# Macaron block: block-quantised gated feed-forward, multi-head attention, second feed-forward

A Trainium2 kernel in raw Bass, and a series of changes to it. Each change is traced through the code, then its result is given.

The kernel runs one block over 2048 tokens: a half-weighted gated feed-forward, 16-head attention in fp16 high and low parts, and a second feed-forward. For each `ffn` the vector engine normalises and quantises the rows into `t1` and `qscale`, Pool multiplies codes by scales in eight column groups, and the tensor engine, ACT and the vector engine pipeline the gate, hidden and down products over `PAIRS` = 8 steps. The attention phase projects q, k and v, splits each into high and low halves, stores them to DRAM through the sync queue, and works through the heads in pairs; the output projection then transposes `o_hi` and `o_lo` through PSUM banks 0 to 3. SBUF phases share one `arena`, and every order between engines is made by counting semaphores, many of whose waits carry an offset such as `CREDIT`.

## The inputs

The reference program's inputs, by name, type and shape:

~~~text
L0_attn_y: float32 [1, 2048, 128]
L0_attn_Wq: float32 [1024, 128]
L0_attn_bq: float32 [1024]
L0_attn_Wk: float32 [1024, 128]
L0_attn_bk: float32 [1024]
L0_attn_Wv: float32 [1024, 128]
L0_attn_bv: float32 [1024]
L0_attn_Wo: float32 [128, 1024]
L0_attn_bo: float32 [128]
L0_ffn_w_gate: float32 [352, 128]
L0_ffn_w_up: float32 [352, 128]
L0_ffn_w_down: float32 [128, 352]
~~~

## The kernel

This version passes the check below. Parts that the changes do not touch are left out, as marked.

~~~python
from contextlib import ExitStack
import math
import concourse.bass as bass
from concourse import mybir
F32, F16, BF16, I32 = mybir.dt.float32, mybir.dt.float16, mybir.dt.bfloat16, mybir.dt.int32
ALU, ACT, AX = mybir.AluOpType, mybir.ActivationFunctionType, mybir.AxisListType
P = 128
N, D = 2048, 128
H, DK = 16, 64
E = H * DK
FF = 352
QB = 16
T = N // P
PAIRS = H // 2
FC = 3
FREM = FF - 2 * P
WS = 256.0
VW = 2 * DK + 1
QW = 512
UNITS = N // QW
STEPS = T // 2
HS = UNITS * STEPS
PS = 2 * HS
LEAD = 3
VLEAD = 2
NP = 5
RING = 4
KB4 = N // QW
MXH = T * KB4
OFF = 8
PRE = 2 * OFF
LNP = math.log(256.0)
PQ = 6 * P
OB = 4
MAGIC = 1.5 * 2.0 ** 22
EPS = 1e-5
CREDIT, DMA_CREDIT, OB_CREDIT = 2, 16, 4
def macaron_kernel(nc, y, wq_t, wk_t, wv_t, wo_t, bq, bk, bv, bo, w_gate, w_up, w_down, out):
    ctx = ExitStack()
    with ctx:
        def sb(name, shape, dt):
            return ctx.enter_context(nc.sbuf_tensor(name, shape, dt))
        def sem(name):
            return ctx.enter_context(nc.semaphore(name))
        def dram(name, shape, dt):
            return nc.dram_tensor(name, shape, dt).ap()
# ... lines 47 to 71 left out
        def tiles(a, n):
            return a.rearrange("p (t c) -> p t c", t=n)
        ARENA = 183000 // 4
        arena = sb("arena", [P, ARENA], F32)
        top = {}
        def phase(name):
            top[name] = 0
            def take(n, dt=F32):
                words = n if dt == F32 else (n + 1) // 2
                a = top[name]
                top[name] += (words + 7) // 8 * 8
                assert top[name] <= ARENA, (name, top[name] * 4)
                v = arena[:, a:a + words]
                return v if dt == F32 else v.bitcast(dt)
            return take
        OUT_AREA = T * E
        def area(name, start):
            take = phase(name)
            top[name] = start
            return take
        C = area("o", 0)
        o_hi = C(T * E, F16).rearrange("p (t e) -> p t e", t=T)
        o_lo = C(T * E, F16).rearrange("p (t e) -> p t e", t=T)
        B = area("proj", 0)
# ... lines 96 to 103 left out
        C = area("att", OUT_AREA)
        qa, ka, qb, kb, mq, mk = (C(2 * N, F16) for _ in range(6))
        vs_ = C(2 * T * VW, F16)
        vs = vs_.rearrange("p (a t c) -> p a t c", a=2, t=T)
        pf_, pl_ = C(RING * 2 * QW), C(RING * 2 * QW, F16)
        oc = C(4 * VW)
        rs = C(4)
        on = C(4 * DK)
        on2 = C(4 * DK)
        ot_ = C(2 * OB * QW, F16)
        ot_hi, ot_lo = ([ot_[:, (OB * h + b) * QW:(OB * h + b + 1) * QW] for b in range(OB)] for h in range(2))
        qf = [[pf_[:, 0:N]] * 2, [pf_[:, N:2 * N], ot_.bitcast(F32)]]
        s_hi = [[a[:, s * N:(s + 1) * N] for a in (pl_, ka)] for s in range(2)]
        s_lo = [[a[:, s * N:(s + 1) * N] for a in (qa, vs_)] for s in range(2)]
        vf = [pf_[:, s * E:(s + 1) * E] for s in range(2)]
        pf = pf_.rearrange("p (r c) -> p r c", r=RING)
        pl = pl_.rearrange("p (r c) -> p r c", r=RING)
        halves = lambda a: a.rearrange("p (a n) -> p a n", a=2)
# ... lines 122 to 124 left out
        A = area("ffn", OUT_AREA)
# ... lines 126 to 128 left out
        xt = A(4 * P, F16)
        sil = A(2 * FF)
        hbuf, hm, hq = A(2 * FF), A(2 * FF), A(2 * FF)
        hs_ = A(2 * FF)
        ht = A(2 * FC * P)
        hsc = A(3 * 2 * FF // QB)
        WALL = 2 * FC * P + FF
        wraw, wdq = A(WALL), A(WALL)
        ps = ctx.enter_context(nc.psum_tensor("ps", [P, 8, 512], F32))
        x_in, w_in, p_in, o_in = sem("x_in"), sem("w_in"), sem("p_in"), sem("o_in")
        ident_ready = sem("ident_ready")
        straight = sem("straight")
        sqrt_in, sqrt_out = sem("sqrt_in"), sem("sqrt_out")
        w_quant, w_turned, w_copied = sem("w_quant"), sem("w_turned"), sem("w_copied")
        gu_hi_done, gu_lo_done, bias_done, bias_added = (
            sem("gu_hi_done"), sem("gu_lo_done"), sem("bias_done"), sem("bias_added"))
        bv_spread = sem("bv_spread")
        x_biased, wo_split = sem("x_biased"), sem("wo_split")
        x_codes, pool_chain = sem("x_codes"), sem("pool_chain")
        xs_ready, x_turned, xt_ready = sem("xs_ready"), sem("x_turned"), sem("xt_ready")
        gu_done, sil_done, mul_done = sem("gu_done"), sem("sil_done"), sem("mul_done")
        h_chain, hq_ready, h_turned, ht_ready = sem("h_chain"), sem("hq_ready"), sem("h_turned"), sem("ht_ready")
        down_done, res_done = sem("down_done"), sem("res_done")
        xnt_done, xhi_done, xlo_done = sem("xnt_done"), sem("xhi_done"), sem("xlo_done")
        wsplit = sem("wsplit")
# ... lines 154 to 172 left out
        y_half = sem("y_half")
        out_sem = sem("out_sem")
        block = ctx.enter_context(nc.Block())
        x_rows = y.rearrange("o (t p) d -> p (o t) d", p=P)
        out_rows = out.rearrange("o (t p) d -> p (o t) d", p=P)
        xflat = x[:, :, :].rearrange("p t d -> p (t d)")
        HCH = 9
        def max_work(j):
            at = 2 * (j + OFF)
            par = 1 if at < MXH else (0 if at < 2 * MXH else 1)
            return [(par, (at + i) % MXH) for i in range(2)]
        def pool_share(s, last):
            return 4 * P if last and s >= HS - OFF else PQ
        TURN = (HS - OFF, PS - OFF)
        RING0 = MXH + 1 + PRE
        RINGP = 2 * MXH + 2
        @block.sync
        def _(sp):
            sp.dma_start(x[:, :, :], x_rows).then_inc(x_in, 16)
            for c in range(2):
                sp.dma_start(tiles(wraw[:, 0:3 * P], FC)[:, c, :], w_gate[c * P:(c + 1) * P, :]).then_inc(w_in, 16)
                sp.dma_start(tiles(wraw[:, 3 * P:6 * P], FC)[:, c, :], w_up[c * P:(c + 1) * P, :]).then_inc(w_in, 16)
            sp.dma_start(wraw[0:FREM, 2 * P:3 * P], w_gate[2 * P:FF, :]).then_inc(w_in, 16)
            sp.dma_start(wraw[0:FREM, 5 * P:6 * P], w_up[2 * P:FF, :]).then_inc(w_in, 16)
            sp.dma_start(wraw[:, 6 * P:WALL], w_down).then_inc(w_in, 16)
            for i, w in enumerate((wq_t, wk_t, wv_t)):
                sp.dma_start(wf[:, i * E:(i + 1) * E], w).then_inc(p_in, 16)
            sp.dma_start(bqk[:, 0:PAIRS], bq).then_inc(p_in, 16)
            sp.dma_start(bqk[:, PAIRS:2 * PAIRS], bk).then_inc(p_in, 16)
            sp.dma_start(wo_sb[:, :, :], wo_t.rearrange("(c p) d -> p c d", p=P)).then_inc(o_in, 16)
            sp.dma_start(bo_row[:, :], bo.partition_broadcast(P)).then_inc(o_in, 16)
            sp.dma_start(bv_col[:, :], bv).then_inc(o_in, 16)
            def store_qk(i, b, row):
                for s, (hi, lo) in enumerate(((q_hi, q_lo), (k_hi, k_lo))):
                    sp.wait_ge(qk_hi[s], i + 1)
                    sp.dma_start(hi[row, :], s_hi[s][b]).then_inc(qk_out[s][b], 16)
                    sp.wait_ge(qk_lo[s], CREDIT + i + 1)
                    sp.dma_start(lo[row, :], s_lo[s][b]).then_inc(qk_out[s][b], 16)
            def load_m(row, a):
                r = bass.ds(row, DK)
                sp.dma_start(mq[0:DK, a, :], q_hi[r, :]).then_inc(m_in[a], 16)
                sp.dma_start(mq[DK:P, a, :], q_lo[r, :]).then_inc(m_in[a], 16)
                sp.dma_start(mk[0:DK, a, :], k_hi[r, :]).then_inc(m_in[a], 16)
                sp.dma_start(mk[DK:P, a, :], k_hi[r, :]).then_inc(m_in[a], 16)
            def load_set(row, a):
                r = bass.ds(row, DK)
                sp.dma_start(ka[0:DK, a, :], k_hi[r, :]).then_inc(set_in[a], 16)
                sp.dma_start(ka[DK:P, a, :], k_hi[r, :]).then_inc(set_in[a], 16)
                sp.dma_start(qa[0:DK, a, :], q_hi[r, :]).then_inc(set_in[a], 16)
                sp.dma_start(qa[DK:P, a, :], q_lo[r, :]).then_inc(set_in[a], 16)
                sp.dma_start(kb[0:DK, a, :], k_lo[r, :]).then_inc(set_in[a], 16)
                sp.dma_start(qb[0:DK, a, :], q_hi[r, :]).then_inc(set_in[a], 16)
            def load_v(n, a):
                sp.dma_start(vs[:, a, :, :], v_all[:, :, bass.ds(n, 1), :].rearrange("p t o c -> p t (o c)")
                             ).then_inc(v_in[a], 16)
            def store_mrow(a):
                sp.dma_start(qb[DK:DK + 1, a, :].rearrange("o (t p) -> o t p", t=T), mrow[:, a, :]
                             ).then_inc(mrow_in[a], 16)
# ... lines 231 to 236 left out
            with sp.Fori(0, PAIRS // 2 - 1, 1) as i:
                for b in range(2):
                    store_qk(2 * i + 2 + b, b, bass.ds(2 * P * i + (2 + b) * P, P))
            for b in range(2):
                for s in range(2):
                    sp.wait_ge(qk_out[s][b], DMA_CREDIT + 32 * PAIRS // 2)
            sp.wait_ge(pads, 2)
            load_set(0, 0)
            load_set(DK, 1)
            with sp.Fori(0, T // 4, 1) as i:
                for s in range(4):
                    sp.wait_ge(vlo_done, CREDIT + 4 * i + s + 1)
                    sp.dma_start(v_all[:, bass.ds(4 * i + s, 1), :, :].rearrange("p o h c -> p (o h c)"),
                                 v_st[s]).then_inc(v_out[s], 16)
            for s in range(4):
                sp.wait_ge(v_out[s], DMA_CREDIT + 16 * T // 4)
            load_v(0, 0)
            load_v(1, 1)
            sp.wait_ge(ring_free, CREDIT + MXH + 1)
            store_mrow(0)
            with sp.Fori(0, PAIRS - 1, 1) as p:
# ... lines 258 to 275 left out
            with sp.Fori(0, PAIRS, 1) as i:
                sp.wait_ge(res_done, CREDIT + PAIRS + i + 1)
                sp.dma_start(out_rows[:, bass.ds(2 * i, 2), :], x[:, bass.ds(2 * i, 2), :]).then_inc(out_sem, 16)
            sp.wait_ge(out_sem, 16 * PAIRS)
        @block.gpsimd
        def _(pool):
# ... lines 282 to 286 left out
            for s in (*qk_out[0], *qk_out[1], *v_out):
                pool.sem_inc(s, DMA_CREDIT)
            nc.gpsimd.memset(ident[:, :], 0.0).then_inc(ident_ready, 1)
            pool.wait_ge(ident_ready, 1)
            nc.gpsimd.affine_select(out=ident[:, :], in_=ident[:, :], compare_op=ALU.not_equal, fill=1.0, base=0,
                                    pattern=[[-1, P]], channel_multiplier=1).then_inc(ident_ready, 1)
            pool.wait_ge(ident_ready, 2)
            nc.gpsimd.tensor_copy(ident16[:, :], ident[:, :]).then_inc(ident_ready, 1)
            pool.wait_ge(o_in, 16 * 3)
            nc.gpsimd.tensor_copy(bv_wide[:, :, :], bv_col[:, :].unsqueeze(2).broadcast_to([P, PAIRS, P])
                                  ).then_inc(bv_spread, 1)
            def ffn(k):
                XB = 2 * D // QB
                for i in range(PAIRS):
                    pool.wait_ge(x_codes, 2 * k + min(i, 1) + 1)
                    n = 3 * (PAIRS * k + i)
                    cols = slice(i * 2 * D, (i + 1) * 2 * D)
                    blocks = lambda a: a.rearrange("p (b c) -> p b c", c=QB)
                    scale = qscale[:, i * XB:(i + 1) * XB].unsqueeze(2).broadcast_to([P, XB, QB])
                    nc.gpsimd.tensor_tensor(blocks(xs_hi[:, cols]), blocks(t1[:, cols]), scale, ALU.mult
                                            ).then_inc(pool_chain, 1)
                    pool.wait_ge(pool_chain, n + 1)
                    nc.gpsimd.tensor_tensor(blocks(xs), blocks(t1[:, cols]), scale, ALU.mult
                                            ).then_inc(pool_chain, 1)
                    pool.wait_ge(pool_chain, n + 2)
                    nc.gpsimd.tensor_tensor(xs_lo[:, cols], xs, xs_hi[:, cols], ALU.subtract
                                            ).then_inc(pool_chain, 1)
                    pool.wait_ge(pool_chain, n + 3)
                HB = 2 * FF // QB
                with pool.Fori(0, PAIRS, 1) as i:
                    g = PAIRS * k + i
                    pool.wait_ge(h_turned, CREDIT + g)
                    pool.wait_ge(h_chain, CREDIT + (g + 1) * HCH)
                    nc.gpsimd.tensor_tensor(hs_.rearrange("p (b c) -> p b c", c=QB),
                                            hq.rearrange("p (b c) -> p b c", c=QB),
                                            hsc[:, HB:2 * HB].unsqueeze(2).broadcast_to([P, HB, QB]), ALU.mult
                                            ).then_inc(hq_ready, 1)
            ffn(0)
            pool.wait_ge(p_in, 16 * 5)
            nc.gpsimd.tensor_scalar(wf, wf, WS, 1.0, ALU.mult, ALU.mult).then_inc(wsplit, 1)
            pool.wait_ge(wsplit, 1)
            nc.gpsimd.tensor_copy(w_hi, wf).then_inc(wsplit, 1)
            pool.wait_ge(wsplit, 2)
            nc.gpsimd.tensor_tensor(w_lo, wf, w_hi, ALU.subtract).then_inc(wsplit, 1)
            pool.wait_ge(bias_added, 1)
            nc.gpsimd.tensor_tensor(x[:, :, :], x[:, :, :], bo_all[:, :].unsqueeze(1).broadcast_to([P, T, D]), ALU.add
                                    ).then_inc(x_biased, 1)
            nc.gpsimd.tensor_scalar(wo_sb[:, :, :], wo_sb[:, :, :], WS, 1.0, ALU.mult, ALU.mult).then_inc(wo_split, 1)
            pool.wait_ge(wo_split, 1)
            nc.gpsimd.tensor_copy(wo2[:, :, 0:D], wo_sb[:, :, :]).then_inc(wo_split, 1)
            pool.wait_ge(wo_split, 2)
            nc.gpsimd.tensor_tensor(wo2[:, :, D:2 * D], wo_sb[:, :, :], wo2[:, :, 0:D], ALU.subtract
                                    ).then_inc(wo_split, 1)
            with pool.Fori(0, PAIRS // 2, 1) as i:
                for b in range(2):
                    pool.wait_ge(qk_hi[1], 2 * i + b + 1)
                    nc.gpsimd.tensor_tensor(s_lo[1][b], qf[1][b], s_hi[1][b], ALU.subtract).then_inc(qk_lo[1], 1)
            with pool.Fori(0, T // 4, 1) as i:
                for s in range(4):
                    pool.wait_ge(vhi_done, 4 * i + s + 1)
                    v3 = v_st[s].rearrange("p (h c) -> p h c", h=H)
                    nc.gpsimd.tensor_tensor(v3[:, :, 0:DK], vf[s % 2].rearrange("p (h c) -> p h c", h=H),
                                            v3[:, :, DK:2 * DK], ALU.subtract).then_inc(vlo_done, 1)
            def split(s, p, last=False):
                r, n = s % RING, pool_share(s, last)
                pool.wait_ge(exps, PS * p + s + 1)
                nc.gpsimd.tensor_tensor(pl[:, r, 0:n], pf[:, r, 0:n], pf[:, r, 0:n].bitcast(BF16)[:, 1::2],
                                        ALU.subtract).then_inc(split_p, 1)
            for s in range(LEAD):
                split(s, 0)
# ... lines 357 to 363 left out
        def _(act):
            def square_root(k):
                act.wait_ge(sqrt_in, k + 1)
                nc.scalar.activation(ln_s[:, 1, :], ln_s[:, 0, :], ACT.Sqrt).then_inc(sqrt_out, 1)
            def copy_x(g):
                act.wait_ge(x_turned, g + 1)
                act.wait_ge(gu_done, g)
                nc.scalar.activation(xt, ps[:, 0, :], ACT.Copy).then_inc(xt_ready, 1)
            def silu(g):
                act.wait_ge(gu_done, g + 1)
                act.wait_ge(mul_done, g)
                nc.scalar.activation(tiles(sil, 2), ps[:, 1:5:2, 0:FF], ACT.Silu, scale=1.0 / WS).then_inc(sil_done, 1)
            def copy_h(g):
                act.wait_ge(h_turned, CREDIT + g + 1)
                act.wait_ge(down_done, CREDIT + g)
                h4 = ht.rearrange("p (t c) -> p t c", t=2)
                nc.scalar.activation(h4[:, :, 0:2 * P], ps[:, 5:7, 0:2 * P], ACT.Copy).then_inc(ht_ready, 1)
                nc.scalar.activation(h4[0:FREM, :, 2 * P:3 * P], ps[0:FREM, 5:7, 2 * P:3 * P],
                                     ACT.Copy).then_inc(ht_ready, 1)
            def ffn(k):
                g0 = PAIRS * k
                copy_x(g0)
                silu(g0)
                copy_x(g0 + 1)
                silu(g0 + 1)
                copy_x(g0 + 2)
                with act.Fori(0, PAIRS - 3, 1) as i:
                    copy_h(g0 + i)
                    silu(g0 + i + 2)
                    copy_x(g0 + i + 3)
                for i in range(PAIRS - 3, PAIRS):
                    copy_h(g0 + i)
                    if i + 2 < PAIRS:
                        silu(g0 + i + 2)
            square_root(0)
            act.wait_ge(w_turned, 1)
            nc.scalar.activation(gu_hi[:, :, :], ps[:, 0:2, 0:FF], ACT.Copy, scale=WS).then_inc(gu_hi_done, 1)
            nc.scalar.activation(wd_t[:, 0:2, :], tiles(ps[:, 2, 0:2 * P], 2), ACT.Copy).then_inc(w_copied, 1)
            nc.scalar.activation(wd_t[0:FREM, 2, :], ps[0:FREM, 2, 2 * P:3 * P], ACT.Copy).then_inc(w_copied, 1)
            ffn(0)
            square_root(1)
            for c in range(4):
                act.wait_ge(xnt_done, c + 1)
                nc.scalar.activation(xt_hi[:, c * QW:(c + 1) * QW], ps[:, c, :], ACT.Copy).then_inc(xhi_done, 1)
            with act.Fori(0, PAIRS // 2, 1) as i:
                for b in range(2):
                    for s in range(2):
                        act.wait_ge(proj_done, 4 * i + 2 * b + s + 1)
                        act.wait_ge(qk_lo[s], CREDIT + 2 * i + b - s)
                        nc.scalar.activation(qf[s][b].rearrange("p (b c) -> p b c", b=4),
                                             ps[:, 4 * s:4 * s + 4, :], ACT.Identity, scale=1.0 / WS,
                                             bias=bqk[:, bass.ds(s * PAIRS + 2 * i + b, 1)]).then_inc(qf_done, 1)
            for s in range(2):
                act.wait_ge(qk_lo[s], CREDIT + PAIRS)
            act.wait_ge(ones_set, 4)
            with act.Fori(0, T // 4, 1) as i:
                for s in range(4):
                    act.wait_ge(vproj_done, 4 * i + s + 1)
                    act.wait_ge(vlo_done, CREDIT + 4 * i + s - 1)
                    b = s % 2
                    nc.scalar.activation(vf[b].rearrange("p (b c) -> p b c", b=2), ps[:, 2 * b:2 * b + 2, :],
                                         ACT.Copy, scale=1.0 / WS).then_inc(vf_done, 1)
                    act.wait_ge(v_out[s], DMA_CREDIT + 16 * i)
                    act.wait_ge(vf_done, CREDIT + 4 * i + s + 1)
                    nc.scalar.activation(v_st[s].rearrange("p (h c) -> p h c", h=H)[:, :, DK:2 * DK],
                                         vf[b].rearrange("p (h c) -> p h c", h=H), ACT.Copy).then_inc(vhi_done, 1)
            def exp(s, p):
                g = PS * p + s
                act.wait_ge(scores, g + 1)
                if s >= RING:
                    act.wait_ge(pv, CREDIT + g - RING + 1)
                elif not (isinstance(p, int) and p == 0):
                    act.wait_ge(pv, CREDIT + PS * p + s - RING + 1)
                nc.scalar.activation(pf[:, s % RING, :].rearrange("p (b c) -> p b c", b=2),
                                     ps[:, 2 * (s % 2):2 * (s % 2) + 2, :], ACT.Exp, scale=DK ** -0.5,
                                     bias=lnp_col[:, 0:1]).then_inc(exps, 1)
            def copy_o(u, p):
                act.wait_ge(pv, CREDIT + PS * p + (u + 1) * STEPS)
                if isinstance(p, int) and p == 0 and u == 0:
                    pass
                else:
                    act.wait_ge(post, CREDIT + NP * (2 * UNITS * p + u))
                nc.scalar.activation(oc.rearrange("p (b c) -> p b c", b=2), ps[:, 4:6, 0:2 * VW],
                                     ACT.Copy).then_inc(ocopy, 1)
            act.wait_ge(pads, 2)
            for s in range(LEAD):
                exp(s, 0)
# ... lines 451 to 460 left out
            with act.Fori(0, 2 * UNITS, 1) as g:
                for c in range(OB):
                    act.wait_ge(o_turned, OB * g + c + 1)
                    act.wait_ge(oproj, OB_CREDIT + OB * (g - 1) + c + 1)
                    nc.scalar.activation(ot_hi[c], ps[:, 2 * (c % 2), :], ACT.Copy).then_inc(othi_done, 1)
            square_root(2)
            ffn(1)
        @block.vector
        def _(dve):
            done = [0]
            def link(ins):
                done[0] += 1
                ins.then_inc(straight, 1)
                dve.wait_ge(straight, done[0])
            def loose(ins):
                done[0] += 1
                ins.then_inc(straight, 1)
            def norm_stats(some):
                for t in some:
                    loose(nc.vector.bn_stats(stats[:, t, :], x[:, t, :]))
# ... lines 481 to 491 left out
                link(nc.vector.tensor_scalar(both, both, 0.5, None, ALU.mult))
                link(nc.vector.reciprocal(rstd, both))
                for t in range(T):
                    loose(nc.vector.tensor_scalar(dst[:, t * D:(t + 1) * D], x[:, t, :], mv[:, t, 0:1],
                                                  rstd[:, t:t + 1], ALU.subtract, ALU.mult))
                dve.wait_ge(straight, done[0])
            def quantise(chain, src, codes, m, inv, scale, am, n):
                blocks = lambda a: a[:, 0:n].rearrange("p (b c) -> p b c", c=QB)
                nb = n // QB
                wide = lambda a: a[:, 0:nb].unsqueeze(2).broadcast_to([P, nb, QB])
                chain(nc.vector.tensor_reduce(am[:, 0:nb], blocks(src), AX.X, ALU.max, apply_absolute_value=True))
                chain(nc.vector.tensor_scalar(scale[:, 0:nb], am[:, 0:nb], 1.0 / 6.0, 1e-12, ALU.mult, ALU.max))
                chain(nc.vector.reciprocal(inv[:, 0:nb], scale[:, 0:nb]))
                chain(nc.vector.tensor_scalar(inv[:, 0:nb], inv[:, 0:nb], 1.0 - 2.0 ** -22, None, ALU.mult))
                chain(nc.vector.tensor_tensor(blocks(codes), blocks(src), wide(inv), ALU.mult))
                chain(nc.vector.tensor_scalar(m[:, 0:n].bitcast(I32), codes[:, 0:n].bitcast(I32), 0x7F800000, None,
                                              ALU.bitwise_and))
                chain(nc.vector.tensor_scalar(m[:, 0:n], m[:, 0:n], 1.0, MAGIC, ALU.max, ALU.mult))
                chain(nc.vector.tensor_tensor(codes[:, 0:n], codes[:, 0:n], m[:, 0:n], ALU.add))
                chain(nc.vector.tensor_tensor(codes[:, 0:n], codes[:, 0:n], m[:, 0:n], ALU.subtract))
            def wide(a, nb):
                return a.unsqueeze(2).broadcast_to([P, nb, QB])
            HB = 2 * FF // QB
            def gate(g):
                dve.wait_ge(sil_done, g + 1)
                dve.wait_ge(h_chain, CREDIT + g * HCH)
                nc.vector.scalar_tensor_tensor(out=tiles(hbuf, 2), in0=ps[:, 2:5:2, 0:FF], scalar=1.0 / WS,
                                               in1=tiles(sil, 2), op0=ALU.mult, op1=ALU.mult
                                               ).then_inc(mul_done, 1)
            def quant_h(g):
                n = [0]
                def chain(ins):
                    n[0] += 1
                    ins.then_inc(h_chain, 1)
                    dve.wait_ge(h_chain, CREDIT + g * HCH + n[0])
                    if n[0] == 1:
                        dve.wait_ge(hq_ready, CREDIT + g)
                dve.wait_ge(mul_done, g + 1)
                am, sc, iv = (hsc[:, i * HB:(i + 1) * HB] for i in range(3))
                quantise(chain, hbuf, hq, hm, iv, sc, am, 2 * FF)
                assert n[0] == HCH
            def residual(g, i):
                dve.wait_ge(down_done, CREDIT + g + 1)
                xx = x[:, bass.ds(2 * i, 2), :]
                nc.vector.scalar_tensor_tensor(out=xx, in0=tiles(ps[:, 7, 0:2 * D], 2), scalar=0.5, in1=xx,
                                               op0=ALU.mult, op1=ALU.add).then_inc(res_done, 1)
            def ffn(k):
                xb = 2 * D // QB
                quantise(link, xn, t1, t2, qinv, qscale, amax, 2 * D)
                dve.sem_inc(x_codes, 1)
                if k == 0:
                    split_weights()
                quantise(link, xn[:, 2 * D:], t1[:, 2 * D:], t2, qinv[:, xb:], qscale[:, xb:], amax[:, xb:],
                         (T - 2) * D)
                dve.sem_inc(x_codes, 1)
                g0 = PAIRS * k
                for i in range(2):
                    gate(g0 + i)
                    quant_h(g0 + i)
                with dve.Fori(0, PAIRS - 2, 1) as i:
                    gate(g0 + i + 2)
                    residual(g0 + i, i)
                    quant_h(g0 + i + 2)
                residual(g0 + PAIRS - 2, PAIRS - 2)
                residual(g0 + PAIRS - 1, PAIRS - 1)
            nc.vector.memset(lnp_col[:, :], LNP).then_inc(pads, 1)
            dve.wait_ge(x_in, 16)
            norm_stats(range(T))
# ... lines 560 to 565 left out
            nc.vector.tensor_tensor(wdq.rearrange("p (b c) -> p b c", c=QB),
                                    t1[:, 0:WALL].rearrange("p (b c) -> p b c", c=QB),
                                    wide(qscale[:, 0:nb], nb), ALU.mult).then_inc(w_quant, 1)
            dve.wait_ge(w_quant, 1)
            def split_weights():
                dve.wait_ge(gu_hi_done, 1)
                nc.vector.scalar_tensor_tensor(out=gu_lo[:, :, :], in0=ps[:, 0:2, 0:FF], scalar=WS,
                                               in1=gu_hi[:, :, :], op0=ALU.mult, op1=ALU.subtract
                                               ).then_inc(gu_lo_done, 1)
# ... lines 575 to 581 left out
            for c in range(4):
                dve.wait_ge(xhi_done, c + 1)
                nc.vector.tensor_tensor(xt_lo[:, c * QW:(c + 1) * QW], ps[:, c, :],
                                        xt_hi[:, c * QW:(c + 1) * QW], ALU.subtract).then_inc(xlo_done, 1)
            dve.wait_ge(bias_done, 1)
            nc.vector.tensor_tensor(bo_all[:, :], bo_row[:, :], ps[:, 7, 0:D], ALU.add).then_inc(bias_added, 1)
            link(nc.vector.memset(kb[DK:P, :, :], 0.0))
            loose(nc.vector.memset(kb[DK:DK + 1, :, :], 1.0))
            link(nc.vector.memset(qb[DK:P, :, :], 0.0))
            nc.vector.memset(rs, 0.0).then_inc(pads, 1)
            with dve.Fori(0, PAIRS // 2, 1) as i:
                for b in range(2):
                    for s in range(2):
                        dve.wait_ge(qk_out[s][b], DMA_CREDIT + 32 * i)
                        dve.wait_ge(qf_done, CREDIT + 4 * i + 2 * b + s + 1)
                        nc.vector.tensor_copy(s_hi[s][b], qf[s][b]).then_inc(qk_hi[s], 1)
                        if s == 0:
                            dve.wait_ge(qk_hi[0], 2 * i + b + 1)
                            nc.vector.tensor_tensor(s_lo[0][b], qf[0][b], s_hi[0][b], ALU.subtract
                                                    ).then_inc(qk_lo[0], 1)
            def block_max(par, m, ring, p):
                at = RING0 + RINGP * p + ring if p is not None else ring
                dve.wait_ge(ring_full, at + 1)
                nc.vector.tensor_reduce(mx[:, par, m:m + 1], ps[:, 6 + ring_slot(ring, p), :], AX.X, ALU.max
                                        ).then_inc(ring_free, 1)
            def ring_slot(ring, p):
                return (ring + (RING0 if p is not None else 0)) % 2
            def row_of_max(par, ring, p, n):
                at = RING0 + RINGP * p + ring if p is not None else ring
                dve.wait_ge(ring_free, CREDIT + at)
                nc.vector.tensor_reduce(mneg[:, par, :], mx[:, par, :].rearrange("p (q k) -> p q k", k=KB4),
                                        AX.X, ALU.max, negate=True).then_inc(mneg_ready, 1)
                dve.wait_ge(ring_full, at + 1)
                nc.vector.tensor_copy(mrow[:, par, :], ps[0:T, 6 + ring_slot(ring, p), 0:P]).then_inc(ring_free, 1)
            def split(s, p, last=False):
                r, n = s % RING, pool_share(s, last)
                dve.wait_ge(exps, PS * p + s + 1)
                nc.vector.tensor_tensor(pl[:, r, n:2 * QW], pf[:, r, n:2 * QW],
                                        pf[:, r, n:2 * QW].bitcast(BF16)[:, 1::2],
                                        ALU.subtract).then_inc(split_v, 1)
            def normalise(u, part, p):
                g = 2 * UNITS * p + u
# ... lines 624 to 641 left out
                else:
                    nc.vector.tensor_tensor(o_lo[here], n3, o_hi[here], ALU.subtract).then_inc(post, 1)
            with dve.Fori(0, T // 4, 1) as i:
                dve.wait_ge(mx_moved, CREDIT + i)
# ... lines 646 to 693 left out
            for b in range(UNITS):
                for c in range(PAIRS):
                    n = PAIRS * b + c
                    dve.wait_ge(o_turned, n + 1)
                    if n >= OB:
                        dve.wait_ge(oproj, OB_CREDIT + n - OB + 1)
                    nc.vector.tensor_copy(ot_lo[n % OB], ps[:, 2 * (c % 2) + 1, :]).then_inc(otlo_done, 1)
                    if b and c == 1:
                        join(b - 1)
# ... lines 703 to 706 left out
        def _(pe):
# ... lines 708 to 719 left out
            def turn_x(g, i):
                pe.wait_ge(pool_chain, 3 * (g + 1))
                pe.wait_ge(xt_ready, g)
                for h, part in enumerate((xs_hi, xs_lo)):
                    for t in range(2):
                        last = nc.tensor.matmul(ps[:, 0, (2 * h + t) * P:(2 * h + t + 1) * P],
                                                part[:, bass.ds(i * 2 * D + t * D, D)], ident16[:, :],
                                                start=True, stop=True)
                last.then_inc(x_turned, 1)
            def gate_up(g):
                pe.wait_ge(xt_ready, g + 1)
                pe.wait_ge(mul_done, g)
                for t in range(2):
                    hi, lo = xt[:, t * P:(t + 1) * P], xt[:, (2 + t) * P:(3 + t) * P]
                    for a, b, first, final in ((hi, gu_hi, True, False), (hi, gu_lo, False, False),
                                               (lo, gu_hi, False, True)):
                        for w in range(2):
                            last = nc.tensor.matmul(ps[:, 1 + 2 * t + w, 0:FF], a, b[:, w, :],
                                                    start=first, stop=final)
                last.then_inc(gu_done, 1)
            def turn_h(g):
                pe.wait_ge(hq_ready, CREDIT + g + 1)
                pe.wait_ge(ht_ready, CREDIT + 2 * g)
                for t in range(2):
                    for c in range(FC):
                        r = P if c < 2 else FREM
                        last = nc.tensor.transpose(ps[0:r, 5 + t, c * P:(c + 1) * P],
                                                   hs_[:, t * FF + c * P:t * FF + c * P + r], ident[:, :])
                last.then_inc(h_turned, 1)
            def down(g):
                pe.wait_ge(ht_ready, CREDIT + 2 * (g + 1))
                pe.wait_ge(res_done, CREDIT + g)
                for t in range(2):
                    for c in range(FC):
                        r = P if c < 2 else FREM
                        last = nc.tensor.matmul(ps[:, 7, t * D:(t + 1) * D],
                                                ht[0:r, (t * FC + c) * P:(t * FC + c + 1) * P], wd_t[0:r, c, :],
                                                start=(c == 0), stop=(c == FC - 1))
                last.then_inc(down_done, 1)
            def ffn(k):
                g0 = PAIRS * k
                turn_x(g0, 0)
                gate_up(g0)
                turn_x(g0 + 1, 1)
                gate_up(g0 + 1)
                turn_x(g0 + 2, 2)
                with pe.Fori(0, PAIRS - 3, 1) as i:
                    turn_h(g0 + i)
                    gate_up(g0 + i + 2)
                    turn_x(g0 + i + 3, i + 3)
                    down(g0 + i)
                for i in range(PAIRS - 3, PAIRS):
                    turn_h(g0 + i)
                    if i + 2 < PAIRS:
                        gate_up(g0 + i + 2)
                    down(g0 + i)
            pe.wait_ge(w_copied, 2)
            pe.wait_ge(gu_lo_done, 1)
            ffn(0)
            pe.wait_ge(res_done, CREDIT + PAIRS)
            pe.wait_ge(ones_set, 1)
            for c in range(4):
# ... lines 782 to 794 left out
            with pe.Fori(0, PAIRS, 1) as i:
                for s in range(2):
                    pe.wait_ge(qf_done, CREDIT + 2 * i + s - 1)
                    for b in range(4):
                        w = bass.ds(i * P + s * E, P)
# ... lines 800 to 803 left out
                        last = nc.tensor.matmul(o, w_lo[:, w], xt_hi[:, tok], start=False, stop=True)
                    last.then_inc(proj_done, 1)
            pe.wait_ge(qf_done, CREDIT + 2 * PAIRS)
            pe.wait_ge(m_in[0], 64)
            with pe.Fori(0, T // 4, 1) as i:
                for s in range(4):
                    pe.wait_ge(vf_done, CREDIT + 4 * i + s - 1)
                    tok = bass.ds(i * 4 * P + s * P, P)
                    for c in range(2):
                        o = ps[:, 2 * (s % 2) + c, :]
                        w = slice(2 * E + c * QW, 2 * E + (c + 1) * QW)
                        for n, (a, b) in enumerate(((xt_hi, w_hi), (xt_hi, w_lo), (xt_lo, w_hi))):
# ... lines 816 to 818 left out
                            if n != 1:
                                m = 2 * c + n // 2
                                pe.wait_ge(ring_free, CREDIT + 4 * KB4 * i + KB4 * s + m - 1)
                                nc.tensor.matmul(ps[:, 6 + m % 2, :], mq[:, 0, tok], mk[:, 0, m * QW:(m + 1) * QW],
                                                 start=True, stop=True).then_inc(ring_full, 1)
            pe.wait_ge(vlo_done, CREDIT + T)
            def slot(ring, p):
                return 6 + (ring + (RING0 if p is not None else 0)) % 2
            def at(ring, p):
                return RING0 + RINGP * p + ring if p is not None else ring
            def max_block(par, m, ring, p):
                if p is not None or ring >= 2:
                    pe.wait_ge(ring_free, CREDIT + at(ring, p) - 1)
                nc.tensor.matmul(ps[:, slot(ring, p), :], mq[:, par, (m // KB4) * P:(m // KB4 + 1) * P],
                                 mk[:, par, (m % KB4) * QW:(m % KB4 + 1) * QW], start=True, stop=True
                                 ).then_inc(ring_full, 1)
            def turn_max(par, ring, p, n):
                pe.wait_ge(mneg_ready, n + 1)
                pe.wait_ge(ring_free, CREDIT + at(ring, p) - 1)
                nc.tensor.matmul(ps[0:T, slot(ring, p), 0:P], mneg[:, par, :], ident[:, :], start=True, stop=True
                                 ).then_inc(ring_full, 1)
# ... lines 840 to 905 left out
            pair(PAIRS - 1, True)
            pe.wait_ge(post, CREDIT + NP * 2 * UNITS * PAIRS)
            pe.wait_ge(ocopy, CREDIT + 2 * UNITS * PAIRS)
            pe.wait_ge(wo_split, 3)
            with pe.Fori(0, UNITS // 2, 1) as i:
                def turn(n):
                    b, c = n // PAIRS, n % PAIRS
                    for h, o in enumerate((o_hi, o_lo)):
                        for t in range(4):
                            last = nc.tensor.matmul(
                                ps[:, 2 * (c % 2) + h, t * P:(t + 1) * P],
                                o[:, bass.ds(8 * i + 4 * b + t, 1), c * P:(c + 1) * P
                                  ].rearrange("p o c -> p (o c)"),
                                ident16[:, :], start=True, stop=True)
                    last.then_inc(o_turned, 1)
                turn(0)
                for n in range(2 * PAIRS):
                    b, c = n // PAIRS, n % PAIRS
                    if n + 1 < 2 * PAIRS:
                        turn(n + 1)
                    pe.wait_ge(othi_done, CREDIT + 2 * PAIRS * i + n + 1)
                    pe.wait_ge(otlo_done, CREDIT + 2 * PAIRS * i + n + 1)
                    if c == 0:
                        pe.wait_ge(y_added, CREDIT + 2 * i + b - 1)
# ... lines 930 to 938 left out
_INS = ["y", "wq_t", "wk_t", "wv_t", "wo_t", "bq", "bk", "bv", "bo", "w_gate", "w_up", "w_down"]
def kernel(L0_attn_y, L0_attn_Wq, L0_attn_bq, L0_attn_Wk, L0_attn_bk, L0_attn_Wv, L0_attn_bv, L0_attn_Wo,
# ... lines 941 to 953 left out
    args = [nc.dram_tensor(f"in_{n}", arrays[n].shape, mybir.dt.from_np(arrays[n].dtype), kind="ExternalInput").ap()
            for n in _INS]
    out = nc.dram_tensor("out_0", (1, N, D), F32, kind="ExternalOutput").ap()
# ... lines 957 to 960 left out
~~~

## The check

Each version is built for the chip and then run in the instruction-level simulator with its race detector on. The run must end, and the outputs must be finite and agree with the reference within bounds. A version can fail by a data race (a PSUM bank conflict among them), a semaphore race, a deadlock, NaN or inf, wrong values, a read of memory that it has not written, or a refusal by the build. The simulator fills memory that was never written with NaN and refuses most reads of bytes that still belong to an earlier tile.

## Change 1, to the kernel above

~~~diff
--- before.py
+++ after.py
@@ -27,7 +27,7 @@
 RING = 4
 KB4 = N // QW
 MXH = T * KB4
-OFF = 8
+OFF = 6
 PRE = 2 * OFF
 LNP = math.log(256.0)
 PQ = 6 * P
@@ -132,6 +132,7 @@
         hs_ = A(2 * FF)
         ht = A(2 * FC * P)
         hsc = A(3 * 2 * FF // QB)
+        hsc2, hd = A(2 * FF // QB), A(2 * FF)
         WALL = 2 * FC * P + FF
         wraw, wdq = A(WALL), A(WALL)
         ps = ctx.enter_context(nc.psum_tensor("ps", [P, 8, 512], F32))
@@ -144,6 +145,7 @@
             sem("gu_hi_done"), sem("gu_lo_done"), sem("bias_done"), sem("bias_added"))
         bv_spread = sem("bv_spread")
         x_biased, wo_split = sem("x_biased"), sem("wo_split")
+        h_taken = sem("h_taken")
         x_codes, pool_chain = sem("x_codes"), sem("pool_chain")
         xs_ready, x_turned, xt_ready = sem("xs_ready"), sem("x_turned"), sem("xt_ready")
         gu_done, sil_done, mul_done = sem("gu_done"), sem("sil_done"), sem("mul_done")
@@ -176,7 +178,7 @@
         x_rows = y.rearrange("o (t p) d -> p (o t) d", p=P)
         out_rows = out.rearrange("o (t p) d -> p (o t) d", p=P)
         xflat = x[:, :, :].rearrange("p t d -> p (t d)")
-        HCH = 9
+        HCH = 8
         def max_work(j):
             at = 2 * (j + OFF)
             par = 1 if at < MXH else (0 if at < 2 * MXH else 1)
@@ -240,14 +242,14 @@
             for b in range(2):
                 for s in range(2):
                     sp.wait_ge(qk_out[s][b], DMA_CREDIT + 32 * PAIRS // 2)
-            sp.wait_ge(pads, 2)
-            load_set(0, 0)
-            load_set(DK, 1)
             with sp.Fori(0, T // 4, 1) as i:
                 for s in range(4):
                     sp.wait_ge(vlo_done, CREDIT + 4 * i + s + 1)
                     sp.dma_start(v_all[:, bass.ds(4 * i + s, 1), :, :].rearrange("p o h c -> p (o h c)"),
                                  v_st[s]).then_inc(v_out[s], 16)
+            sp.wait_ge(pads, 2)
+            load_set(0, 0)
+            load_set(DK, 1)
             for s in range(4):
                 sp.wait_ge(v_out[s], DMA_CREDIT + 16 * T // 4)
             load_v(0, 0)
@@ -296,9 +298,9 @@
             nc.gpsimd.tensor_copy(bv_wide[:, :, :], bv_col[:, :].unsqueeze(2).broadcast_to([P, PAIRS, P])
                                   ).then_inc(bv_spread, 1)
             def ffn(k):
+                pool.wait_ge(x_codes, k + 1)
                 XB = 2 * D // QB
                 for i in range(PAIRS):
-                    pool.wait_ge(x_codes, 2 * k + min(i, 1) + 1)
                     n = 3 * (PAIRS * k + i)
                     cols = slice(i * 2 * D, (i + 1) * 2 * D)
                     blocks = lambda a: a.rearrange("p (b c) -> p b c", c=QB)
@@ -388,13 +390,13 @@
                 silu(g0 + 1)
                 copy_x(g0 + 2)
                 with act.Fori(0, PAIRS - 3, 1) as i:
+                    silu(g0 + i + 2)
                     copy_h(g0 + i)
-                    silu(g0 + i + 2)
                     copy_x(g0 + i + 3)
                 for i in range(PAIRS - 3, PAIRS):
-                    copy_h(g0 + i)
                     if i + 2 < PAIRS:
                         silu(g0 + i + 2)
+                    copy_h(g0 + i)
             square_root(0)
             act.wait_ge(w_turned, 1)
             nc.scalar.activation(gu_hi[:, :, :], ps[:, 0:2, 0:FF], ACT.Copy, scale=WS).then_inc(gu_hi_done, 1)
@@ -495,7 +497,7 @@
                     loose(nc.vector.tensor_scalar(dst[:, t * D:(t + 1) * D], x[:, t, :], mv[:, t, 0:1],
                                                   rstd[:, t:t + 1], ALU.subtract, ALU.mult))
                 dve.wait_ge(straight, done[0])
-            def quantise(chain, src, codes, m, inv, scale, am, n):
+            def quantise(chain, src, codes, m, inv, scale, am, n, whole=True):
                 blocks = lambda a: a[:, 0:n].rearrange("p (b c) -> p b c", c=QB)
                 nb = n // QB
                 wide = lambda a: a[:, 0:nb].unsqueeze(2).broadcast_to([P, nb, QB])
@@ -508,7 +510,8 @@
                                               ALU.bitwise_and))
                 chain(nc.vector.tensor_scalar(m[:, 0:n], m[:, 0:n], 1.0, MAGIC, ALU.max, ALU.mult))
                 chain(nc.vector.tensor_tensor(codes[:, 0:n], codes[:, 0:n], m[:, 0:n], ALU.add))
-                chain(nc.vector.tensor_tensor(codes[:, 0:n], codes[:, 0:n], m[:, 0:n], ALU.subtract))
+                if whole:
+                    chain(nc.vector.tensor_tensor(codes[:, 0:n], codes[:, 0:n], m[:, 0:n], ALU.subtract))
             def wide(a, nb):
                 return a.unsqueeze(2).broadcast_to([P, nb, QB])
             HB = 2 * FF // QB
@@ -524,11 +527,11 @@
                     n[0] += 1
                     ins.then_inc(h_chain, 1)
                     dve.wait_ge(h_chain, CREDIT + g * HCH + n[0])
-                    if n[0] == 1:
-                        dve.wait_ge(hq_ready, CREDIT + g)
+                    if n[0] in (1, 4):
+                        dve.wait_ge(h_taken, CREDIT + 2 * g - 1 + n[0] // 4)
                 dve.wait_ge(mul_done, g + 1)
                 am, sc, iv = (hsc[:, i * HB:(i + 1) * HB] for i in range(3))
-                quantise(chain, hbuf, hq, hm, iv, sc, am, 2 * FF)
+                quantise(chain, hbuf, hq, hm, iv, sc, am, 2 * FF, whole=False)
                 assert n[0] == HCH
             def residual(g, i):
                 dve.wait_ge(down_done, CREDIT + g + 1)
@@ -764,14 +767,14 @@
                 gate_up(g0 + 1)
                 turn_x(g0 + 2, 2)
                 with pe.Fori(0, PAIRS - 3, 1) as i:
+                    gate_up(g0 + i + 2)
                     turn_h(g0 + i)
-                    gate_up(g0 + i + 2)
                     turn_x(g0 + i + 3, i + 3)
                     down(g0 + i)
                 for i in range(PAIRS - 3, PAIRS):
-                    turn_h(g0 + i)
                     if i + 2 < PAIRS:
                         gate_up(g0 + i + 2)
+                    turn_h(g0 + i)
                     down(g0 + i)
             pe.wait_ge(w_copied, 2)
             pe.wait_ge(gu_lo_done, 1)
~~~

The change lowers `OFF`, reorders `load_set`, `silu`/`copy_h` and `gate_up`/`turn_h`, gives Pool one `x_codes` wait per `ffn`, ends the hidden-layer `quantise` a step earlier, and makes `quant_h` wait on `h_taken`. Two things are to be checked: whether every `t1` column Pool reads is final once `x_codes` reaches `k + 1`, and whether `h_taken` is raised to each value `quant_h` awaits.

The vector engine's `ffn` still calls `quantise` twice and raises `x_codes` after each call. The first covers `2 * D` = 256 columns of `t1` and 16 of `qscale`; the second writes `t1[:, 2 * D:]` and `qscale[:, xb:]`, columns 16 to 127. For `k` = 0 Pool waits only for 1, which the first call gives. After that only `pool_chain`, which Pool raises itself, paces it, so at `i` = 1 it reads `t1` columns 256 to 511 and `qscale` columns 16 to 31. Meanwhile `split_weights` waits for `gu_hi_done`, from ACT, and the second `quantise` runs through `link`, which waits on `straight`. Its `tensor_scalar` into `scale` overwrites `qscale` columns Pool reads, with nothing ordering the two: a data race.

`h_taken` is created by this diff, whose lines only wait for it. `quant_h` at `g` = 0 asks for `CREDIT - 1` = 1, so the vector engine would stop there: a second fault. That wait is issued after the second `quantise`, so the race on `qscale` is met first.

Verdict: it fails with a data race.

Result: the version failed with a data race.

~~~text
RaceCondition: Single-core race (core 0)
WRITE(qscale) without proper synchronization with prior op READ(qscale) which is Pool instruction #14, but this WRITE is only synchronized with Pool instructions through #8.
Prior Instruction I-369 :  PL TensorTensor wait:S[pool_chain]>=4 out=[dt.float32@arena_set+22528:[[45750, 128], [1, 256]]] in=[dt.float32@arena_set+18688:[[45750, 128], [1, 256]], dt.float32@qscale_set+16:[[128, 128], [1, 16], [0, 16]]] op=AluOpType.mult  update:S[pool_chain]++1
[cut]
~~~

## Change 2, to the kernel above

~~~diff
--- before.py
+++ after.py
@@ -110,9 +110,8 @@
         rs = C(4)
         on = C(4 * DK)
         on2 = C(4 * DK)
-        ot_ = C(2 * OB * QW, F16)
-        ot_hi, ot_lo = ([ot_[:, (OB * h + b) * QW:(OB * h + b + 1) * QW] for b in range(OB)] for h in range(2))
-        qf = [[pf_[:, 0:N]] * 2, [pf_[:, N:2 * N], ot_.bitcast(F32)]]
+        ot_hi, ot_lo = [C(QW, F16) for _ in range(OB)], [C(QW, F16) for _ in range(OB)]
+        qf = [pf_[:, s * N:(s + 1) * N] for s in range(2)]
         s_hi = [[a[:, s * N:(s + 1) * N] for a in (pl_, ka)] for s in range(2)]
         s_lo = [[a[:, s * N:(s + 1) * N] for a in (qa, vs_)] for s in range(2)]
         vf = [pf_[:, s * E:(s + 1) * E] for s in range(2)]
@@ -296,9 +295,9 @@
             nc.gpsimd.tensor_copy(bv_wide[:, :, :], bv_col[:, :].unsqueeze(2).broadcast_to([P, PAIRS, P])
                                   ).then_inc(bv_spread, 1)
             def ffn(k):
+                pool.wait_ge(x_codes, k + 1)
                 XB = 2 * D // QB
                 for i in range(PAIRS):
-                    pool.wait_ge(x_codes, 2 * k + min(i, 1) + 1)
                     n = 3 * (PAIRS * k + i)
                     cols = slice(i * 2 * D, (i + 1) * 2 * D)
                     blocks = lambda a: a.rearrange("p (b c) -> p b c", c=QB)
@@ -329,6 +328,16 @@
             pool.wait_ge(wsplit, 2)
             nc.gpsimd.tensor_tensor(w_lo, wf, w_hi, ALU.subtract).then_inc(wsplit, 1)
             pool.wait_ge(bias_added, 1)
+            with pool.Fori(0, PAIRS // 2, 1) as i:
+                for b in range(2):
+                    pool.wait_ge(qk_hi[1], 2 * i + b + 1)
+                    nc.gpsimd.tensor_tensor(s_lo[1][b], qf[1], s_hi[1][b], ALU.subtract).then_inc(qk_lo[1], 1)
+            with pool.Fori(0, T // 4, 1) as i:
+                for s in range(4):
+                    pool.wait_ge(vhi_done, 4 * i + s + 1)
+                    v3 = v_st[s].rearrange("p (h c) -> p h c", h=H)
+                    nc.gpsimd.tensor_tensor(v3[:, :, 0:DK], vf[s % 2].rearrange("p (h c) -> p h c", h=H),
+                                            v3[:, :, DK:2 * DK], ALU.subtract).then_inc(vlo_done, 1)
             nc.gpsimd.tensor_tensor(x[:, :, :], x[:, :, :], bo_all[:, :].unsqueeze(1).broadcast_to([P, T, D]), ALU.add
                                     ).then_inc(x_biased, 1)
             nc.gpsimd.tensor_scalar(wo_sb[:, :, :], wo_sb[:, :, :], WS, 1.0, ALU.mult, ALU.mult).then_inc(wo_split, 1)
@@ -337,16 +346,6 @@
             pool.wait_ge(wo_split, 2)
             nc.gpsimd.tensor_tensor(wo2[:, :, D:2 * D], wo_sb[:, :, :], wo2[:, :, 0:D], ALU.subtract
                                     ).then_inc(wo_split, 1)
-            with pool.Fori(0, PAIRS // 2, 1) as i:
-                for b in range(2):
-                    pool.wait_ge(qk_hi[1], 2 * i + b + 1)
-                    nc.gpsimd.tensor_tensor(s_lo[1][b], qf[1][b], s_hi[1][b], ALU.subtract).then_inc(qk_lo[1], 1)
-            with pool.Fori(0, T // 4, 1) as i:
-                for s in range(4):
-                    pool.wait_ge(vhi_done, 4 * i + s + 1)
-                    v3 = v_st[s].rearrange("p (h c) -> p h c", h=H)
-                    nc.gpsimd.tensor_tensor(v3[:, :, 0:DK], vf[s % 2].rearrange("p (h c) -> p h c", h=H),
-                                            v3[:, :, DK:2 * DK], ALU.subtract).then_inc(vlo_done, 1)
             def split(s, p, last=False):
                 r, n = s % RING, pool_share(s, last)
                 pool.wait_ge(exps, PS * p + s + 1)
@@ -405,14 +404,13 @@
             for c in range(4):
                 act.wait_ge(xnt_done, c + 1)
                 nc.scalar.activation(xt_hi[:, c * QW:(c + 1) * QW], ps[:, c, :], ACT.Copy).then_inc(xhi_done, 1)
-            with act.Fori(0, PAIRS // 2, 1) as i:
-                for b in range(2):
-                    for s in range(2):
-                        act.wait_ge(proj_done, 4 * i + 2 * b + s + 1)
-                        act.wait_ge(qk_lo[s], CREDIT + 2 * i + b - s)
-                        nc.scalar.activation(qf[s][b].rearrange("p (b c) -> p b c", b=4),
-                                             ps[:, 4 * s:4 * s + 4, :], ACT.Identity, scale=1.0 / WS,
-                                             bias=bqk[:, bass.ds(s * PAIRS + 2 * i + b, 1)]).then_inc(qf_done, 1)
+            with act.Fori(0, PAIRS, 1) as i:
+                for s in range(2):
+                    act.wait_ge(proj_done, 2 * i + s + 1)
+                    act.wait_ge(qk_lo[s], CREDIT + i)
+                    nc.scalar.activation(qf[s].rearrange("p (b c) -> p b c", b=4), ps[:, 4 * s:4 * s + 4, :],
+                                         ACT.Identity, scale=1.0 / WS, bias=bqk[:, bass.ds(s * PAIRS + i, 1)]
+                                         ).then_inc(qf_done, 1)
             for s in range(2):
                 act.wait_ge(qk_lo[s], CREDIT + PAIRS)
             act.wait_ge(ones_set, 4)
@@ -536,14 +534,10 @@
                 nc.vector.scalar_tensor_tensor(out=xx, in0=tiles(ps[:, 7, 0:2 * D], 2), scalar=0.5, in1=xx,
                                                op0=ALU.mult, op1=ALU.add).then_inc(res_done, 1)
             def ffn(k):
-                xb = 2 * D // QB
-                quantise(link, xn, t1, t2, qinv, qscale, amax, 2 * D)
+                quantise(link, xn, t1, t2, qinv, qscale, amax, T * D)
                 dve.sem_inc(x_codes, 1)
                 if k == 0:
                     split_weights()
-                quantise(link, xn[:, 2 * D:], t1[:, 2 * D:], t2, qinv[:, xb:], qscale[:, xb:], amax[:, xb:],
-                         (T - 2) * D)
-                dve.sem_inc(x_codes, 1)
                 g0 = PAIRS * k
                 for i in range(2):
                     gate(g0 + i)
@@ -594,10 +588,10 @@
                     for s in range(2):
                         dve.wait_ge(qk_out[s][b], DMA_CREDIT + 32 * i)
                         dve.wait_ge(qf_done, CREDIT + 4 * i + 2 * b + s + 1)
-                        nc.vector.tensor_copy(s_hi[s][b], qf[s][b]).then_inc(qk_hi[s], 1)
+                        nc.vector.tensor_copy(s_hi[s][b], qf[s]).then_inc(qk_hi[s], 1)
                         if s == 0:
                             dve.wait_ge(qk_hi[0], 2 * i + b + 1)
-                            nc.vector.tensor_tensor(s_lo[0][b], qf[0][b], s_hi[0][b], ALU.subtract
+                            nc.vector.tensor_tensor(s_lo[0][b], qf[0], s_hi[0][b], ALU.subtract
                                                     ).then_inc(qk_lo[0], 1)
             def block_max(par, m, ring, p):
                 at = RING0 + RINGP * p + ring if p is not None else ring
~~~

The change makes `qf` single-buffered, quantises `xn` in one call with one `x_codes` step, and moves Pool's `s_lo[1]` and `v_st` loops ahead of the `x` bias and `wo2` split. Two things are to be checked: whether the `qk_lo` waits hold each `qf` overwrite until all readers finish, and whether nothing those loops depend on waits for `x_biased` or `wo_split`.

`qf[0]` is read by the vector engine's `tensor_copy` and by its subtraction, which waits for the copy's `qk_hi[0]` and raises `qk_lo[0]`. `qf[1]` is read by the copy that raises `qk_hi[1]` and by Pool's subtraction, which waits for that count and raises `qk_lo[1]`. ACT's pass `i` waits for `CREDIT + i`, so `i` subtractions, each behind its copy, are complete before the slice is overwritten. Both counts must reach `CREDIT + PAIRS` before `vf` reuses `pf_`.

Pool's first loop needs `qk_hi[1]`. Behind it stand `qf_done`, `proj_done`, the previous pass's `qk_lo`, and `qk_out`, whose stores wait for `qk_hi` and `qk_lo`. The second needs `vhi_done`, behind which stand `vproj_done`, `v_out`, `vf_done`, `ring_free`, `mx_moved`, `m_in[0]`, `ones_set` and earlier `vlo_done`; no printed line waits for `x_biased`. The projections read `xt_hi`, `xt_lo`, `w_hi` and `w_lo`, the last two split above the loops; the bias add changes `x` only. `pe.wait_ge(wo_split, 3)` stands after `pair(PAIRS - 1, True)`.

One `quantise` over `T * D` columns raises `x_codes` once per `ffn`, which matches `k + 1`.

Verdict: it passes the check.

Result: the version passed the check.

## Change 3, on top of change 2

~~~diff
--- before.py
+++ after.py
@@ -903,6 +903,8 @@
             pe.wait_ge(wo_split, 3)
             with pe.Fori(0, UNITS // 2, 1) as i:
                 def turn(n):
+                    pe.wait_ge(othi_done, CREDIT + 2 * PAIRS * i + n - 1)
+                    pe.wait_ge(otlo_done, CREDIT + 2 * PAIRS * i + n - 1)
                     b, c = n // PAIRS, n % PAIRS
                     for h, o in enumerate((o_hi, o_lo)):
                         for t in range(4):
~~~

The change makes the tensor engine wait on `othi_done` and `otlo_done` at the start of each `turn` in the output projection. Two things are to be checked: whether both counts can reach `CREDIT + 2 * PAIRS * i + n - 1` without work the tensor engine issues only later, and whether the `ps` banks `turn(n)` writes have been read by both copies by then.

ACT and the vector engine each make 32 copies, `2 * UNITS` times `OB` and `UNITS` times `PAIRS`. The tensor engine's last older wait asks for `CREDIT` + 16 + 15 + 1 = `CREDIT` + 32, so in the version it starts from both counts begin at `CREDIT`. In the first pass `turn(0)` and `turn(1)` ask for `CREDIT` - 1 and `CREDIT`, present from the start. `turn(n + 1)` is issued in iteration `n` and asks for `CREDIT` + 16`i` + `n`; for `n` of 1 or more, iteration `n` - 1 has already waited for that same value. In the second pass `turn(0)` and `turn(1)` ask for `CREDIT` + 15 and `CREDIT` + 16, and the first pass ended on a wait for `CREDIT` + 16. No new wait exceeds a value already seen.

`turn(n)` writes banks `2 * (c % 2)` and the next one. `PAIRS` is 8, so `c` has the parity of `n` and the previous user is `turn(n - 2)`. ACT reads the first bank, the vector engine the second. The Trainium skill's PSUM page makes both queues strict FIFO, so the awaited count covers copy `n` - 2 on each.

Verdict: it passes the check.

Result: the version passed the check.

## Change 4, to the kernel above

~~~diff
--- before.py
+++ after.py
@@ -909,6 +909,8 @@
             pe.wait_ge(wo_split, 3)
             with pe.Fori(0, UNITS // 2, 1) as i:
                 def turn(n):
+                    pe.wait_ge(othi_done, CREDIT + 2 * PAIRS * i + n - 1)
+                    pe.wait_ge(otlo_done, CREDIT + 2 * PAIRS * i + n - 1)
                     b, c = n // PAIRS, n % PAIRS
                     for h, o in enumerate((o_hi, o_lo)):
                         for t in range(4):
~~~

The change puts two waits, on `othi_done` and `otlo_done`, in front of the matmuls of `turn` in the output projection. Two things are to be checked: whether the `ps` banks reused by `turn(n)` are drained by the copies into `ot_hi` and `ot_lo` beforehand, and whether every awaited value, including those at `turn(0)`, is reachable from matmuls already issued.

`turn(n)` fills banks `2 * (c % 2)` and `2 * (c % 2) + 1` with `c` = `n % PAIRS`. Eight is even, so the banks alternate with `n` and were last filled by `turn(n - 2)`. ACT copies the first into `ot_hi` and raises `othi_done`; the vector engine copies the second into `ot_lo` and raises `otlo_done`. An awaited `CREDIT + 2 * PAIRS * i + n - 1` means that, beyond the credit, copies 0 to `n` - 2 of this pass are complete, in the FIFO order the Trainium skill's PSUM page gives both queues. The banks are drained.

Each engine makes 32 copies and the loop's last wait asks for `CREDIT` + 32, so the counts start at `CREDIT` = 2. `turn(0)` and `turn(1)` of pass 0 ask for 1 and 2. `turn(0)` and `turn(1)` of pass 1 ask for 17 and 18; the end of pass 0 has already waited for 2 + 15 + 1 = 18. Any other `turn(n)` is issued in iteration `n` - 1, and iteration `n` - 2 has already waited for `CREDIT` + 16`i` + `n` - 1. Every awaited value is therefore reached before the new line stands at it.

Verdict: it passes the check.

Result: the version passed the check.

## Change 5, on top of change 3

~~~diff
--- before.py
+++ after.py
@@ -295,9 +295,9 @@
             nc.gpsimd.tensor_copy(bv_wide[:, :, :], bv_col[:, :].unsqueeze(2).broadcast_to([P, PAIRS, P])
                                   ).then_inc(bv_spread, 1)
             def ffn(k):
-                pool.wait_ge(x_codes, k + 1)
                 XB = 2 * D // QB
                 for i in range(PAIRS):
+                    pool.wait_ge(x_codes, 2 * k + min(i, 1) + 1)
                     n = 3 * (PAIRS * k + i)
                     cols = slice(i * 2 * D, (i + 1) * 2 * D)
                     blocks = lambda a: a.rearrange("p (b c) -> p b c", c=QB)
~~~

The change replaces Pool's single `x_codes` wait per `ffn` by one in each iteration, for `2 * k + min(i, 1) + 1`. Two things are to be checked: whether the vector engine raises `x_codes` to each of those values before it needs Pool's results, and whether the `t1` and `qscale` columns read in each iteration are complete when its wait is satisfied.

In the version it starts from, the vector engine's `ffn` calls `quantise` once, over `T * D` = 2048 columns, and raises `x_codes` once. The count is 1 after the call in `ffn(0)` and becomes 2 only in `ffn(1)`. Pool's new wait with `k` = 0 asks for 1 at `i` = 0 and for 2 from `i` = 1 on.

Pool does its three steps for `i` = 0, leaving `pool_chain` at 3, and stops at `i` = 1. The tensor engine passes `turn_x(g0, 0)` and `gate_up(g0)`, then in `turn_x(g0 + 1, 1)` waits for `pool_chain` at 6. ACT, after `silu(g0)`, waits in `copy_x(g0 + 1)` for `x_turned` at 2, which that turn would raise. The vector engine, after `gate(g0)` and `quant_h(g0)`, waits in `gate(g0 + 1)` for `sil_done` at 2, which ACT would raise after that copy. The increment Pool needs lies beyond this gate, in `ffn(1)`, and the circle is closed.

The columns are not at fault: `link` waits for every step, so all of `t1` and `qscale` is complete at 1.

Verdict: it deadlocks.

Result: the version deadlocked.

~~~text
DeadlockException: Deadlock detected!
simulate(): machine quiescent with 8 timeline(s) still parked — deadlock:
  Core 0: DVE waits for ACT, ACT waits for PE, PE waits for PL, PL waits for DVE.
  The program has branches, so an instruction said to be still to come may never run.
  Core 0: DVE is stuck at I-1964 (EventSemaphore, just before kernel.py:516): sil_done (Sem124) is 1 and must be >= 2. ACT I-975 (Activation, kernel.py:374) would add 1, but comes 3 instructions after I-971, where ACT is stuck; 6 more instructions would add to it.
  Core 0: ACT is stuck at I-971 (EventSemaphore, just before kernel.py:370): x_turned (Sem121) is 1 and must be >= 2. PE I-4011 (Matmult, kernel.py:719) would add 1, but comes 4 instructions after I-4007, where PE is stuck; 6 more instructions would add to it.
[cut]
~~~

## Change 6, to the kernel above

~~~diff
--- before.py
+++ after.py
@@ -296,9 +296,9 @@
             nc.gpsimd.tensor_copy(bv_wide[:, :, :], bv_col[:, :].unsqueeze(2).broadcast_to([P, PAIRS, P])
                                   ).then_inc(bv_spread, 1)
             def ffn(k):
+                pool.wait_ge(x_codes, k + 1)
                 XB = 2 * D // QB
                 for i in range(PAIRS):
-                    pool.wait_ge(x_codes, 2 * k + min(i, 1) + 1)
                     n = 3 * (PAIRS * k + i)
                     cols = slice(i * 2 * D, (i + 1) * 2 * D)
                     blocks = lambda a: a.rearrange("p (b c) -> p b c", c=QB)
@@ -541,9 +541,6 @@
                 dve.sem_inc(x_codes, 1)
                 if k == 0:
                     split_weights()
-                quantise(link, xn[:, 2 * D:], t1[:, 2 * D:], t2, qinv[:, xb:], qscale[:, xb:], amax[:, xb:],
-                         (T - 2) * D)
-                dve.sem_inc(x_codes, 1)
                 g0 = PAIRS * k
                 for i in range(2):
                     gate(g0 + i)
~~~

The change removes the second `quantise` call and its `x_codes` increment from the vector engine's `ffn`, and makes Pool wait once per `ffn` for `k + 1`. Two things are to be checked: whether the remaining increments of `x_codes` meet Pool's wait in both calls, and whether all columns of `t1` and `qscale` that Pool reads hold the current codes and scales.

The vector engine's `ffn` keeps one `dve.sem_inc(x_codes, 1)`, so the count is 1 in `ffn(0)` and 2 in `ffn(1)`. Pool asks for `k + 1`, that is 1 and 2. Each wait is met, and only once that call's `quantise` is complete, since `link` waits for each step.

The remaining `quantise` has `n` = `2 * D` = 256: it writes `t1` columns 0 to 255 and `qscale` columns 0 to 15. Pool's loop still runs `PAIRS` = 8 times over `cols` of 256, reaching column 2047 of `t1` and 127 of `qscale`. Before `ffn(0)`, `t1[:, 0:WALL]` held weight codes, and `WALL` is 2 * 3 * 128 + 352 = 1120. At `i` = 1 to 3, columns 256 to 1023, Pool therefore multiplies stale weight codes by weight scales.

At `i` = 4 it reads `t1` columns 1024 to 1279. Those from 1120 up were first filled by the removed call, so this operand in `arena` is only partly written and the read is refused. The values would be wrong in any case: only the first two token tiles have current codes.

Verdict: it reads memory that it has not written, or goes out of bounds.

Result: the version read memory that it had not written, or went out of bounds.

~~~text
RuntimeError: Attempt to read data for sbuf tensor arena (id: 28) accessed memory that's partially uninitialized
~~~
